# A change to a kernel

A Trainium2 kernel in raw Bass. Each change is traced through the code before it is run; then its result is given, and at the end why.

## The inputs

From the reference program:

~~~python
kernel_name = 'mk_xattn_ffn_d1_seqx_r8_f3c8b1'
~~~

The reference program's inputs, by name, type and shape:

~~~text
x: float32 [64, 64, 256]
ctx_2048: float32 [64, 64, 256]
L0_xattn_Wq: float32 [64, 64]
L0_xattn_bq: float32 [64]
L0_xattn_Wk: float32 [64, 64]
L0_xattn_bk: float32 [64]
L0_xattn_Wv: float32 [64, 64]
L0_xattn_bv: float32 [64]
L0_xattn_Wo: float32 [64, 64]
L0_xattn_bo: float32 [64]
L0_ffn_Wr: float32 [16, 256]
L0_ffn_bias: float32 [16]
L0_ffn_Wg: float32 [16, 256, 128]
L0_ffn_Wu: float32 [16, 256, 128]
L0_ffn_Wd: float32 [16, 128, 256]
L0_ffn_sWg: float32 [256, 128]
L0_ffn_sWu: float32 [256, 128]
L0_ffn_sWd: float32 [128, 256]
~~~

## The kernel

This version passes the check below. Parts that the changes do not touch are left out, as marked.

~~~python
# ... lines 1 to 3 stand in the diff
ALU = mybir.AluOpType
ACT = mybir.ActivationFunctionType
AX = mybir.AxisListType
F32 = mybir.dt.float32
BF16 = mybir.dt.bfloat16
I32 = mybir.dt.int32
class Step:
    def __init__(self, r, i=None, turn=4):
        self.r, self.i, self.turn = r, i, turn
    def batch(self, off=0):
        return self.r + off if self.i is None else self.turn * self.i + (self.r + off)
    def pair(self, off=0):
        h = (self.r + off) // 2
        return h if self.i is None else self.turn // 2 * self.i + h
    def mod(self, n, off=0):
        return (self.r + off) % n
    def odd_pair(self, off=0):
        return (self.r + off) // 2 % 2
# ... lines 22 to 24 left out
    def pairs(self, off, per=1, add=0):
        v = per * ((self.r + off) // 2) + add
        return v if self.i is None else (self.turn // 2 * per) * self.i + v
    def turns(self, off, n, per, add=0):
        v = per * ((self.r + off) // n) + add
        return v if self.i is None else (self.turn // n * per) * self.i + v
    def has(self, off, n=64):
        return self.i is not None or 0 <= self.r + off < n
def wait(eng, sem, value, most=None):
    if isinstance(value, int):
        if most is not None:
            value = min(value, most)
        if value <= 0:
            return
    eng.wait_ge(sem, value)
def xattn_moe(nc, x, ctx_in, w6, bias6, rope, ident_in, w_router, b_router, w_gu, w_down,
              shared_gu, shared_down, counts, below, out):
    NB, C, T = 64, 64, 256
    P = 128
    H, D = 8, 8
    ORDER = (0, 2, 4, 6, 1, 3, 5, 7)
    NP = NB // 2
    PARTS = 3
# ... lines 48 to 50 left out
    EPS = 1e-5
    E, I = 16, 128
    TT = NP
    NS = 80
    ROW = T + 4
    BIG = 1024.0
    REGION = 4224
# ... lines 58 to 65 stand in the diff
    scratch = nc.dram_tensor("parts", (NB, SLOTS, C, T), BF16, kind="Internal").ap()
    with ExitStack() as stack:
# ... lines 68 to 71 left out
        def sem(name):
            return stack.enter_context(nc.semaphore(name))
        X = sb("X", [P, NP, T])
# ... lines 75 to 77 left out
        bias = sb("bias", [P, 6])
# ... lines 79 to 103 left out
        O = sb("O", [P, T])
# ... lines 105 to 108 left out
        mv2 = sb("mv2", [P, 2, 2])
        vv = sb("vv", [P, 2, 4])
        newton = sb("newton", [P, 3])
        ring = sb("ring", [P, RING, ROW])
        xT_all = sb("xT_all", [P, TT, 2, P])
        xTs = [xn[:, i].rearrange("p (c n) -> p c n", c=2) for i in range(2)]
        blank = sb("blank", [P, ROW])[:]
# ... lines 116 to 118 left out
        late = parts_sb[:].bitcast(F32)
        sgu = late[:, 0:512].rearrange("p (c i) -> p c i", c=2)
        sd = late[:, 512:768]
        cnt = sb("cnt", [P, E + TT + NS + E * E])
        low = sb("low", [P, 2, P])
        br = sb("br", [P, E])
        LG = sb("LG", [P, TT * E])
        route_sb = sb("route_sb", [P, 8, W])
        GE, PA, PB, OH0, OH1, MM = [route_sb[:, i] for i in range(6)]
        CU = [route_sb[:, 6 + i] for i in range(2)]
        ix = sb("ix", [P, 2, GROUP])[:]
        m1 = sb("m1", [P, 2, TT])[:]
        slot = sb("slot", [P, 2, TT], I32)
        small = sb("small", [P, 12, E])
        base, total, n_f, end, le, per, ones = [small[:, i] for i in range(7)]
        n_i, fill_at = small[:, 7].bitcast(I32), small[:, 8].bitcast(I32)
# ... lines 135 to 137 left out
        owner, first_row = table[:, 0], table[:, 1]
# ... lines 139 to 143 left out
        sg = work[:, 0:2].rearrange("p a b t -> p a (b t)")
        aT = [work[:, 2 + i].rearrange("p b t -> p (b t)") for i in range(2)]
# ... lines 146 to 153 left out
        bank_a = psum("bank_a")
        bank_b = psum("bank_b")
        tile_bank = (bank_a, bank_b)
        up_bank, mid_bank, down_bank = bank_st, (bank_o, bank_s[2]), bank_s[0:2]
        taken = [((n - 11) % 16 % 3, 1)[(n - 11) % 16 == 15] for n in range(2 * H)]
        S_BANK = (taken[:H], taken[H:])
# ... lines 160 to 203 left out
        s_x2 = sem("s_x2")
# ... lines 205 to 212 stand in the diff
        s_wx = sem("s_wx")
        s_wr = sem("s_wr")
        s_blank = sem("s_blank")
# ... lines 216 to 221 stand in the diff
        s_lge = sem("s_lge")
        s_pos = sem("s_pos")
        s_ex = sem("s_ex")
        s_rt = sem("s_rt")
        s_first = sem("s_first")
        s_fill_at = sem("s_fill_at")
# ... lines 228 to 234 left out
        s_sg = sem("s_sg")
        s_ssi = sem("s_ssi")
        s_sa = sem("s_sa")
        s_sd = sem("s_sd")
        s_sx = sem("s_sx")
# ... lines 240 to 243 left out
        s_a = sem("s_a")
        s_h = sem("s_h")
        s_he = sem("s_he")
        s_d = sem("s_d")
        s_ye = sem("s_ye")
        s_comb = sem("s_comb")
        s_hs = sem("s_hs")
        s_second = sem("s_second")
# ... lines 252 to 257 left out
        DRAIN = 64
        LOOP = None
        def steps(eng, step, first=FIRST, loop=LOOP, last=LAST, turn=4):
# ... lines 261 to 269 left out
        def implied(eng, at, sem_, value):
            if at.i is None:
                wait(eng, sem_, value)
        PAD = 64
# ... lines 274 to 280 stand in the diff
        @block.sync
        def _(sp):
            def load_x(g):
                sp.dma_start(X[:, 4 * g:4 * g + 4, :],
# ... lines 285 to 326 left out
            def step(at):
# ... lines 328 to 366 left out
                if at.has(5):
# ... lines 368 to 370 left out
                    dst = scratch.rearrange("(n b) s c t -> n b c s t", b=2)
                    for half in range(2):
                        to = dst[bass.ds(pair, 1), half:half + 1].rearrange("n b c s t -> (n b c) s t")
                        own = parts[C * half:C * half + C, at.odd_pair(5), qk_]
                        sp.dma_start(to[:, PARTS * qk_:PARTS * qk_ + PARTS], own).then_inc(s_ptw[n], 16)
                        if qk_:
# ... lines 377 to 396 stand in the diff
            sp.wait_ge(s_PV, 2 * NB)
# ... lines 398 to 404 stand in the diff
                    g, m = known(at.batch(3)), at.mod(4, 3)
                    for k in range(2):
                        sp.dma_start(pair_in[:, m, k], res[:, bass.ds(g, 1), k]
# ... lines 408 to 418 left out
        def _(pool):
# ... lines 420 to 426 left out
            nc.gpsimd.memset(blank, 0.0).then_inc(s_blank, 1)
            pool.wait_ge(s_blank, 1)
            nc.gpsimd.iota(blank[:, T:T + 1].bitcast(mybir.dt.int32), pattern=[[0, 1]], base=2 * TT * P,
                           channel_multiplier=1).then_inc(s_blank, 1)
            pool.wait_ge(s_blank, 2)
            nc.gpsimd.memset(ring[:, :, T + 1:ROW], 0.0).then_inc(s_id, 1)
            nc.gpsimd.iota(tile_no[:, 0:1].bitcast(I32), pattern=[[0, 1]], base=0,
# ... lines 434 to 474 stand in the diff
                    wait(pool, s_rope, at.value(1, 7))
# ... lines 476 to 483 left out
                if at.has(2):
# ... lines 485 to 490 left out
                    nc.gpsimd.tensor_tensor(Mb[:, c, 1, :], M[:, c, :], Mb[:, c, 0, :],
                                            ALU.subtract).then_inc(s_msp, 1)
                if at.has(6):
                    p, h = at.odd_pair(6), at.mod(2)
                    wait(pool, s_p2, at.value(1, 7))
                    nc.gpsimd.tensor_tensor(parts[:, p, h, 2, :], rest[:, h], parts[:, p, h, 1, :],
# ... lines 497 to 504 stand in the diff
                        pool.compute_val(at.value(1, -3))
                    apart(pool)
                    wait(pool, s_ye, at.value(1, -3))
                    pool.indirect_dma_start(
# ... lines 509 to 511 left out
                        bounds_check=2 * TT * P - 1, oob_is_err=False).then_inc(s_put[at.mod(8, -4)], 16)
            steps(pool, put, 0, (8, 80), NS + 4, 8)
        @block.scalar
# ... lines 515 to 520 stand in the diff
                    for i in range(1, 4):
                        nc.scalar.activation(Qf[i][PAD:P], Qf[0][PAD:P], ACT.Copy).then_inc(s_padc, 1)
                        nc.scalar.activation(Kf[i][PAD:P], Kf[0][PAD:P], ACT.Copy).then_inc(s_padc, 1)
# ... lines 524 to 526 left out
                for k in range(H):
# ... lines 528 to 532 left out
                    if k == 1 and at.r % 2 == 0 and at.has(6):
                        p, pair = at.odd_pair(6), at.pair(6)
                        act.wait_ge(s_rstd1, 1 if at.i is None and pair < 4 else 2)
                        wait(act, s_proj, at.value(1, 3))
                        apart(act)
                        nc.scalar.activation(xn[:, p, :], X[:, bass.ds(pair, 1), :].rearrange("p a t -> p (a t)"),
                                             ACT.Identity, scale=rstd1[:, bass.ds(pair, 1)],
# ... lines 540 to 550 stand in the diff
                        wait(act, s_mr[m], at.turns(1, 2, 16))
                        nc.scalar.activation(Mt[:, m, :], bank_a[:].bitcast(BF16)[0:4 * H, 0:P], ACT.Copy).then_inc(s_tme, 1)
# ... lines 553 to 562 left out
                    if k == 7 and at.r % 2 == 0 and at.has(-2):
                        wait(act, s_BT, at.pairs(-2, add=1))
                        wait(act, s_WO, at.pairs(-2))
                        nc.scalar.activation(OT[:], bank_b[:, 0:T], ACT.Copy).then_inc(s_BTe, 1)
                    if k == 0 and at.r % 2 == 0 and at.has(-6):
                        wait(act, s_xt, at.pairs(-6, add=1))
# ... lines 569 to 578 stand in the diff
            nc.scalar.activation(prob[:, 0, :], prob[:, 1, :], ACT.Exp).then_inc(s_ex, 1)
            def tile(at, n, base):
                if at.has(0, n):
                    implied(act, at, s_g, at.value(1, base - 1))
                    wait(act, s_t, at.value(1, base + 1))
                    nc.scalar.activation(xTs[at.mod(2)][:], tile_bank[at.mod(2)][:, 0:2 * P]
# ... lines 585 to 607 stand in the diff
            def stats(first, end):
                for p in range(first, end + 1):
                    if p < end:
# ... lines 611 to 617 left out
            def scales(first, end):
# ... lines 619 to 621 left out
                nc.vector.scalar_tensor_tensor(shift1[:, first:end], mv1[:, first:end, 0], -1.0,
                                               rstd1[:, first:end], ALU.mult, ALU.mult).then_inc(s_rstd1, 1)
            stats(0, 4)
            dve.wait_ge(s_w, 48)
            nc.vector.tensor_copy(ident_b[:], ident[:]).then_inc(s_bo, 1)
# ... lines 627 to 633 stand in the diff
                dve.wait_ge(s_rt, done[0])
            def by_expert(t):
# ... lines 636 to 642 stand in the diff
                nc.vector.tensor_scalar(base, cnt[:, 0:E], 1024.0, float(REGION), ALU.add, ALU.mult).then_inc(s_const, 1)
                dve.wait_ge(s_const, 3)
# ... lines 645 to 703 stand in the diff
                if n == 3:
                    op = nc.vector.tensor_copy(n_f, n_i)
                if n == 4:
                    nc.vector.tensor_scalar(per, n_f, -float(P), float(REGION), ALU.mult, ALU.add)
                    op = nc.vector.tensor_tensor_scan(end, ones, n_f, 0.0, ALU.mult, ALU.add)
                if n == 5:
                    op = nc.vector.tensor_scalar(le, end, tile_no[:, 1:2], None, ALU.is_le)
                if n == 6:
                    nc.vector.tensor_reduce(tab_f[:, 2:3], le, AX.X, ALU.add)
                    op = nc.vector.tensor_tensor(per, per, le, ALU.mult)
                if n == 7:
                    nc.vector.tensor_scalar(tab_f[:, 0:1], tab_f[:, 2:3], float(E - 1), None, ALU.min)
                    op = nc.vector.tensor_reduce(tab_f[:, 3:4], per, AX.X, ALU.add)
                if n == 8:
                    op = nc.vector.scalar_tensor_tensor(tab_f[:, 1:2], tile_no[:, 1:2], float(P), tab_f[:, 3:4],
                                                        ALU.mult, ALU.add)
# ... lines 720 to 725 stand in the diff
                    if at.r % 2 == 1 and at.has(-3) and k == 3:
                        wait(dve, s_x2, at.pairs(-3, add=1))
                    if at.r % 2 == 1 and at.has(-3) and k == 4:
                        wait(dve, s_st2, at.pairs(-3, add=1))
# ... lines 730 to 737 left out
                    if k == 2 and at.r % 2 == 1 and at.has(-3):
                        pair = at.pair(-3)
# ... lines 740 to 743 left out
                    if k == 3 and at.r % 2 == 1 and at.has(-3):
                        nc.vector.bn_stats(st2[:], X[:, bass.ds(at.pair(-3), 1), :]
# ... lines 746 to 766 stand in the diff
                            constants()
                        wait(dve, s_lg, at.pairs(-6, add=1))
# ... lines 769 to 779 left out
                    if k == 5 and at.has(-1):
# ... lines 781 to 787 left out
                        half = at.mod(2, -1)
                        if half == 0:
                            wait(dve, s_BT, at.pairs(-1, add=-1))
                        nc.vector.tensor_tensor(
                            On[at.odd_pair(-1)][:, :, C * half:C * half + C]
                            .rearrange("p a (j g e) -> p a j g e", g=2, e=D), o[:, :, :, :, 0:D],
                            rden[:].rearrange("p (a j g o) -> p a j g o", a=2, g=2, o=1)
# ... lines 795 to 823 stand in the diff
                        nc.vector.tensor_tensor(by_expert(Lm), by_expert(LG), over_experts(m1[:, 0, :]),
                                                ALU.subtract).then_inc(s_ex, 1)
                if at.i is None and at.r in rest_of_pairs:
# ... lines 827 to 853 left out
            nc.vector.tensor_tensor(gate[:, 0, :], prob[:, 3, :], prob[:, 0, :], ALU.mult)
            then(nc.vector.tensor_tensor(gate[:, 1, :], prob[:, 1, :], prob[:, 0, :], ALU.mult))
# ... lines 856 to 861 stand in the diff
                    for n in range(4):
                        last = nc.vector.scalar_tensor_tensor(
                            (half_sum[4 * (g % 2) + n], X[:, 4 * g + n, :])[k], pair_in[:, g % 4, k, n, :],
# ... lines 865 to 872 stand in the diff
            pe.wait_ge(s_w, 48)
            nc.tensor.matmul(bank_a[:, 0:1], w[:, 5, :], bias[:, 5:6], start=True, stop=True).then_inc(s_bo, 1)
# ... lines 875 to 878 left out
            def readers(at, bank):
                even = at.r % 2 == 0
                if bank is bank_a:
                    return ((s_tme, at.value(1, 1), NB), (s_On, at.value(1, -1), NB),
                            (s_Ve, at.pairs(0 if even else 1, add=1), NP))
                last, norm = (-4, -8) if even else (-3, -7)
# ... lines 885 to 890 stand in the diff
                if group == 0:
                    wait(pe, s_Ve, at.pairs(0, add=1))
                    wait(pe, s_Oe, at.value(1, 0))
                b = at.mod(2, off)
                for chunk in range(2):
                    for j in range(4):
                        first = 32 * (H * (2 * chunk + b) + 2 * j + group) - (D + 1) * group
# ... lines 898 to 902 left out
            def step(at):
                even = at.r % 2 == 0
                for k in range(H):
# ... lines 906 to 944 left out
                    if even and k == 2 and at.has(-6):
# ... lines 946 to 948 left out
                        for c in range(2):
                            last = nc.tensor.matmul(bank_b[:, 0:E], xT_all[:, at.pair(-6), c, :], wr[:, c, :],
                                                    start=(c == 0), stop=(c == 1))
                        last.then_inc(s_lg, 1)
# ... lines 953 to 959 stand in the diff
                                            ident_b[:]).then_inc(s_TM, 1)
# ... lines 961 to 988 left out
                    if not even and k == 7 and at.has(-5):
                        wait(pe, s_xs, at.pairs(-5, add=1))
                        held(at, bank_b, (s_rope, at.value(1, 7), NB))
                        if at.i is None:
                            wait(pe, s_x2, at.pairs(-3, add=1), NP)
                        for c in range(2):
# ... lines 995 to 1011 stand in the diff
                                                    start=True, stop=True)
                        last.then_inc(s_tabt, 1)
                    n = shared_tile(at, k)
                    if n == 0:
# ... lines 1016 to 1035 stand in the diff
            pe.wait_ge(s_owner, 1)
            def tile(at, n, base, load, gate_up, down):
                if at.has(0, n):
# ... lines 1039 to 1041 left out
                    for c in range(2):
                        last = nc.tensor.transpose(tile_bank[at.mod(2)][:, P * c:P * c + P],
                                                   rows_[:, P * c:P * c + P], ident[:])
                    last.then_inc(s_t, 1)
                if at.has(-1, n):
# ... lines 1047 to 1053 stand in the diff
                        last = nc.tensor.matmul(up_bank[m][:, 0:2 * I], xTs[m][:, c, :], weights(c),
                                                start=(c == 0), stop=(c == 1))
                    last.then_inc(s_g, 1)
                if at.has(-2, n):
                    m = at.mod(2, -2)
                    implied(pe, at, s_he, at.value(1, base - 3))
                    wait(pe, s_a, at.value(1, base - 1))
                    nc.tensor.transpose(mid_bank[m][:, 0:P], ar[m][:], ident[:]).then_inc(s_h, 1)
# ... lines 1062 to 1068 stand in the diff
                    weights = down(at)
                    nc.tensor.matmul(down_bank[m][:, 0:T], aT[m][:, 0:P], weights,
                                     start=True, stop=True).then_inc(s_d, 1)
# ... lines 1072 to 1086 left out
            def expert_of(at, off):
                e = nc.values_load(owner[0:1, bass.ds(at.batch(off), 1)], engines=[mybir.EngineType.PE],
                                   min_val=0, max_val=E - 1,
                                   skip_runtime_bounds_check_because="a count of experts, at most E - 1 by its minimum")
# ... lines 1091 to 1096 stand in the diff
    from concourse.bass_utils import run_bass_kernel_spmd as run
    H, D, T = 8, 8, 256
# ... lines 1099 to 1117 left out
    E, P = 16, 128
# ... lines 1119 to 1133 left out
~~~

## The check

Each version is built for the chip and then run in the instruction-level simulator with its race detector on. The run must end, and the outputs must be finite and agree with the reference within bounds. A version can fail by a data race, a semaphore race, a deadlock, NaN or inf, wrong values, a read of memory that it has not written, or a refusal by the build. The simulator fills memory that was never written with NaN and refuses most reads of bytes that still belong to an earlier tile. The race detector takes semaphore waits and drains, with what follows from them, as order. Queue order serves between TensorE's matmuls and transposes, except in the row-tile case below; on another engine it does not order a compute instruction's write after an earlier compute instruction's read, whatever the distance. It also counts as data races, when nothing orders them, two engines on one PSUM bank and 32-partition quadrant, reads included; two matmuls from different row tiles of one tiling mode into one bank and quadrant; and two Pool instructions in which different Q7 cores both read or both write the same 16 partitions, the cores being counted from each operand's start partition. A wait on an engine's compute instruction covers its earlier compute instructions. Most reads of SBUF or PSUM bytes last written under another tensor's name are refused, padding included.

## Change 1, to the kernel above

~~~diff
--- before.py
+++ after.py
@@ -1,3 +1,4 @@
+import itertools
 from contextlib import ExitStack
 import concourse.bass as bass
 from concourse import mybir
@@ -58,8 +59,19 @@
     BLANK = E * REGION
     RING = 12
     GROUP = 4
+    SIZES = (4,) * 7 + (2, 2)
+    GROUPS = len(SIZES)
     W = GROUP * E
-    ROUTE = 20
+    def first_of(g):
+        return sum(SIZES[:g])
+    def ranked(g, ops):
+        return 1 + sum(16 + n for n in SIZES[:g]) + ops
+    def placed(g, k):
+        return ranked(g, 12 + SIZES[g] + 2 * k + 2)
+    EARLY = 18
+    SPOTS = ((64, 3), (64, 5), (64, 7), (65, 3), (65, 6), (66, 3), (68, 1), (68, 4), (68, 6), (69, 1), (69, 4),
+             (69, 6), (70, 0), (70, 2), (70, 4), (70, 6), (71, 0), (71, 2), (71, 4), (71, 6), (72, 0))
+    LATE_COPY = 28
     slots = nc.dram_tensor("slots", (BLANK + P, ROW), F32, kind="Internal").ap()
     results = nc.dram_tensor("results", (2 * TT * P, T), F32, kind="Internal").ap()
     SLOTS = PARTS + 2 * PARTS - 1
@@ -205,8 +217,6 @@
         s_st2 = sem("s_st2")
         s_guess = sem("s_guess")
         s_nw = sem("s_nw")
-        s_vv = sem("s_vv")
-        s_sh2 = sem("s_sh2")
         s_mv2 = sem("s_mv2")
         s_bo = sem("s_bo")
         s_beff = sem("s_beff")
@@ -216,6 +226,7 @@
         s_fill = sem("s_fill")
         s_id = sem("s_id")
         s_xs = sem("s_xs")
+        s_xc = sem("s_xc")
         s_xt = sem("s_xt")
         s_xte = sem("s_xte")
         s_lg = sem("s_lg")
@@ -274,7 +285,12 @@
         MINUS = -1.0058441162109375
         Qf, Kf = [q.bitcast(F32) for q in Q], [k.bitcast(F32) for k in K]
         def shared_tile(at, k):
-            return 4 * (at.r - DRAIN) + k // 2 if at.r >= DRAIN and k % 2 == 1 else -1
+            return SPOTS.index((at.r, k)) if (at.r, k) in SPOTS else -1
+        def fill_rows(half, engine):
+            _, rows = nc.values_load_multi_w_load_instructions(
+                fill_at[0:1, E // 2 * half:E // 2 * (half + 1)], engines=[engine], min_val=0, max_val=BLANK - P,
+                skip_runtime_bounds_check_because="a region's first row and a count of at most 4096")
+            return rows
         def apart(eng):
             eng.wait_ge(s_w, 48)
         block = stack.enter_context(nc.Block())
@@ -377,20 +393,20 @@
                             sp.dma_start(to[:, 2 * PARTS:SLOTS], own[:, 0:PARTS - 1, :]).then_inc(s_ptw[n], 16)
             steps(sp, step)
             sp.wait_ge(s_fill_at, 1)
-            for e in range(E):
-                row = nc.values_load(fill_at[0:1, e:e + 1], engines=[mybir.EngineType.SP],
-                                     min_val=0, max_val=BLANK - P,
-                                     skip_runtime_bounds_check_because="a region's first row and a count of at most 4096")
+            for row in fill_rows(0, mybir.EngineType.SP):
                 sp.dma_start(slots[bass.ds(row, P), :], blank).then_inc(s_fill, 16)
             def feed(at):
                 if at.has(0, NS):
                     read = known(at.value(1, -7))
-                    row = nc.values_load(first_row[0:1, bass.ds(at.batch(), 1)], engines=[mybir.EngineType.SP],
+                    row = early[at.r] if at.i is None and at.r < 8 else nc.values_load(first_row[0:1, bass.ds(at.batch(), 1)], engines=[mybir.EngineType.SP],
                                          min_val=0, max_val=BLANK,
                                          skip_runtime_bounds_check_because="at most the blank tile's row by its minimum")
                     alone(s_idc, read)
                     sp.dma_start(xg[:, at.mod(8), :], slots[bass.ds(row, P), :]).then_inc(s_xg[at.mod(8)], 16)
             sp.wait_ge(s_owner, 1)
+            _, early = nc.values_load_multi_w_load_instructions(
+                first_row[0:1, 0:8], engines=[mybir.EngineType.SP], min_val=0, max_val=BLANK,
+                skip_runtime_bounds_check_because="at most the blank tile's row by its minimum")
             sp.wait_ge(s_first, 16 * TT)
             sp.wait_ge(s_second, 16 * TT)
             sp.wait_ge(s_fill, 16 * (E + 1))
@@ -398,7 +414,7 @@
             steps(sp, feed, 0, (8, 72), NS, 8)
             for i in range(8):
                 sp.wait_ge(s_put[i], 16 * (NS // 8))
-            res = results[0:2 * TT * P].rearrange("(k g n p) t -> p g k n t", k=2, n=4, p=P)
+            res = results[0:2 * TT * P].rearrange("(k g p n) t -> p g k n t", k=2, n=4, p=P)
             def gather(at):
                 alone(s_comb, at.value(4, 0))
                 if at.has(3, TT // 4):
@@ -434,41 +450,48 @@
                            channel_multiplier=1).then_inc(s_const, 1)
             def number(g, k):
                 first = GROUP * g % RING
-                wait(pool, (s_second, s_first)[k], 16 * GROUP * (g - 2 if k == 0 else g + 1))
-                nc.gpsimd.iota(ring[:, first:first + GROUP, T:T + 1].bitcast(I32), pattern=[[P, GROUP], [0, 1]],
-                               base=TT * P * k + GROUP * P * g, channel_multiplier=1).then_inc(s_id, 1)
+                if GROUP * g < LATE_COPY:
+                    wait(pool, (s_second, s_first)[k], 16 * GROUP * (g - 2 if k == 0 else g + 1))
+                else:
+                    first = (first + GROUP * k) % RING
+                    wait(pool, s_second, 16 * GROUP * (g - 2 + k))
+                nc.gpsimd.iota(ring[:, first:first + GROUP, T:T + 1].bitcast(I32), pattern=[[1, GROUP], [0, 1]],
+                               base=TT * P * k + GROUP * P * g, channel_multiplier=GROUP).then_inc(s_id, 1)
                 pool.wait_ge(s_id, 2 + 2 * g + k)
-            def scatter(k, first, end):
-                pool.wait_ge(s_rt, 1 + ROUTE * (first // GROUP) + (18, 20)[k])
+            def scatter(g, k, first, end):
+                pool.wait_ge(s_rt, placed(g, k))
+                if k == 1 and first >= LATE_COPY:
+                    pool.wait_ge(s_xc, end - LATE_COPY)
                 for n in range(first, end):
+                    row = (n + GROUP * k if n >= LATE_COPY else n) % RING
                     pool.indirect_dma_start(
                         out=slots, out_offset=bass.IndirectOffsetOnAxis(ap=slot[:, k, n:n + 1], axis=0),
-                        in_=ring[:, n % RING, :], in_offset=None).then_inc((s_first, s_second)[k], 16)
+                        in_=ring[:, row, :], in_offset=None).then_inc((s_first, s_second)[k], 16)
             def step(at):
                 g, half = (at.r - 15) // 8, (at.r - 15) % 8 // 2
-                if at.r % 2 == 1 and 0 <= g < TT // GROUP - 2:
+                if at.r % 2 == 1 and 0 <= g < 6:
                     if half % 2 == 0:
                         number(g, half // 2)
                     n = GROUP * g + 2 * (half % 2)
-                    scatter(half // 2, n, n + 2)
+                    scatter(g, half // 2, n, n + 2)
                 if at.r in (63, 65):
-                    g, k = TT // GROUP - 2, (at.r - 63) // 2
-                    number(g, k)
-                    scatter(k, GROUP * g, GROUP * g + GROUP)
+                    k = (at.r - 63) // 2
+                    number(6, k)
+                    scatter(6, k, 24, 28)
+                if at.r == 65:
+                    number(7, 0)
+                    number(7, 1)
+                if at.r == 67:
+                    for k in range(2):
+                        scatter(7, k, 28, 30)
                 if at.r % 2 == 0 and at.has(-4):
                     p = at.odd_pair(-4)
-                    half, y, t = vv[:, p, 1:2], vv[:, p, 3:4], newton[:, 0:1]
+                    y, t = vv[:, p, 3:4], newton[:, 0:1]
                     wait(pool, s_guess, at.pairs(-4, add=1))
-                    n = 0
-                    for _ in range(3):
-                        for dst, a, b, op in ((t, y, y, ALU.mult), (t, t, half, ALU.mult),
-                                              (t, newton[:, 1:2], t, ALU.subtract), (y, y, t, ALU.mult)):
-                            wait(pool, s_nw, at.pairs(-4, 14, n))
-                            nc.gpsimd.tensor_tensor(dst, a, b, op).then_inc(s_nw, 1)
-                            n += 1
-                    wait(pool, s_nw, at.pairs(-4, 14, n))
+                    nc.gpsimd.tensor_tensor(y, vv[:, p, 0:1], newton[:, 1:2], ALU.pow).then_inc(s_nw, 1)
+                    wait(pool, s_nw, at.pairs(-4, 3, 1))
                     nc.gpsimd.tensor_tensor(t, mv2[:, p, 0:1], y, ALU.mult).then_inc(s_nw, 1)
-                    wait(pool, s_nw, at.pairs(-4, 14, n + 1))
+                    wait(pool, s_nw, at.pairs(-4, 3, 2))
                     nc.gpsimd.tensor_tensor(vv[:, p, 0:1], newton[:, 2:3], t, ALU.subtract).then_inc(s_nw, 1)
                 if at.has(6):
                     p, h = at.odd_pair(6), at.mod(2)
@@ -497,8 +520,7 @@
                                             ALU.subtract).then_inc(s_pt, 1)
             steps(pool, step)
             for k in range(2):
-                number(TT // GROUP - 1, k)
-                scatter(k, TT - GROUP, TT)
+                scatter(8, k, 30, 32)
             def put(at):
                 if at.has(-4, NS):
                     if at.i is not None:
@@ -515,6 +537,11 @@
         def _(act):
             act.wait_ge(s_mv1, 4)
             nc.scalar.activation(std1[:, 0:4], mv1[:, 0:4, 1], ACT.Sqrt, bias=eps[:, 0:1]).then_inc(s_std1, 1)
+            fills = []
+            def shared_silu(n):
+                wait(act, s_sa, n - 1)
+                wait(act, s_sg, n + 1)
+                nc.scalar.activation(sg[:, n % 2, 0:I], up_bank[n % 2][:, 0:I], ACT.Silu).then_inc(s_ssi, 1)
             def step(at):
                 if at.i is None and at.r == -5:
                     act.wait_ge(s_pad, 3)
@@ -540,11 +567,15 @@
                                              bias=shift1[:, bass.ds(pair, 1)]).then_inc(s_xn, 1)
                     if k == 6 and at.r % 2 == 0 and at.has(-4):
                         p = at.odd_pair(-4)
-                        wait(act, s_nw, at.pairs(-4, 14, 14))
+                        wait(act, s_nw, at.pairs(-4, 3, 3))
                         wait(act, s_second, at.pairs(-4, 16, 16 - 16 * RING))
                         apart(act)
                         nc.scalar.activation(ring[:, at.pair(-4) % RING, 0:T], X[:, bass.ds(at.pair(-4), 1), :].rearrange("p a t -> p (a t)"),
                                              ACT.Identity, scale=vv[:, p, 3:4], bias=vv[:, p, 0:1]).then_inc(s_xs, 1)
+                        if at.pair(-4) >= LATE_COPY:
+                            act.wait_ge(s_second, 16 * (at.pair(-4) - 7))
+                            nc.scalar.activation(ring[:, (at.pair(-4) + GROUP) % RING, 0:T], X[:, at.pair(-4), :],
+                                                 ACT.Identity, scale=vv[:, p, 3:4], bias=vv[:, p, 0:1]).then_inc(s_xc, 1)
                     if k == 2 and at.has(1):
                         m = at.mod(2, 1)
                         wait(act, s_TM, at.value(1, 2))
@@ -569,10 +600,13 @@
                         nc.scalar.activation(xT_all[:, at.pair(-6)], bank_b[:, 0:2 * P].rearrange("p (c n) -> p c n", c=2),
                                              ACT.Copy).then_inc(s_xte, 1)
                     n = shared_tile(at, k)
-                    if 0 <= n < TT:
-                        wait(act, s_sa, n - 1)
-                        wait(act, s_sg, n + 1)
-                        nc.scalar.activation(sg[:, n % 2, 0:I], up_bank[n % 2][:, 0:I], ACT.Silu).then_inc(s_ssi, 1)
+                    if 0 <= n < EARLY:
+                        shared_silu(n)
+                    if (at.r, k) == (69, 7):
+                        act.wait_ge(s_fill_at, 1)
+                        fills.extend(fill_rows(1, mybir.EngineType.Activation))
+                    if at.r >= 70 and k % 2 == 1 and (at.r - 70) * 4 + k // 2 < E // 2:
+                        act.dma_start(slots[bass.ds(fills[(at.r - 70) * 4 + k // 2], P), :], blank).then_inc(s_fill, 16)
             steps(act, step)
             act.wait_ge(s_ex, 1)
             nc.scalar.activation(Le[:], Lm[:], ACT.Exp).then_inc(s_ex, 1)
@@ -585,23 +619,26 @@
                                          .rearrange("p (c n) -> p c n", c=2), ACT.Copy).then_inc(s_te, 1)
                 if at.has(-3, n):
                     if at.i is None and at.r == 3:
-                        act.wait_ge(s_sd, TT)
+                        act.wait_ge(s_sd, EARLY)
                     implied(act, at, s_d, at.value(1, base - 4))
                     wait(act, s_h, at.value(1, base - 2))
                     nc.scalar.activation(aT[at.mod(2, -3)][:, 0:P], mid_bank[at.mod(2, -3)][:, 0:P],
                                          ACT.Copy).then_inc(s_he, 1)
                 if at.has(-1, n):
                     if at.i is None and at.r == 1:
-                        act.wait_ge(s_sa, TT)
+                        act.wait_ge(s_sa, EARLY)
                     implied(act, at, s_a, at.value(1, base - 2))
                     wait(act, s_g, at.value(1, base))
                     nc.scalar.activation(sg[:, at.mod(2, -1), 0:I], up_bank[at.mod(2, -1)][:, 0:I],
                                          ACT.Silu).then_inc(s_si, 1)
             steps(act, lambda at: tile(at, NS, 0), 0, (8, 80), NS + 3, 8)
+            act.wait_ge(s_a, NS)
+            for n in range(EARLY, TT):
+                shared_silu(n)
         @block.vector
         def _(dve):
             nc.vector.memset(eps[:], EPS)
-            nc.vector.memset(newton[:, 1:2], 1.5)
+            nc.vector.memset(newton[:, 1:2], -0.5)
             nc.vector.memset(newton[:, 2:3], 0.0)
             for piece, fill in ((Qf[0][PAD:P], 0.0), (Kf[0][PAD:MROW], 0.0), (Kf[0][MROW:P], MINUS)):
                 nc.vector.memset(piece, fill).then_inc(s_pad, 1)
@@ -627,7 +664,7 @@
             scales(0, 4)
             dve.wait_ge(s_bo, 2)
             nc.vector.tensor_tensor(beff[:], bank_a[:, 0:1], bias[:, 4:5], ALU.add).then_inc(s_beff, 1)
-            done = [1 + ROUTE * (TT // GROUP)]
+            done = [ranked(GROUPS, 0)]
             def then(ins):
                 done[0] += 1
                 ins.then_inc(s_rt, 1)
@@ -636,7 +673,8 @@
                 return t[:].rearrange("p (n e) -> p n e", e=E)
             def over_experts(v, n=TT):
                 return v.rearrange("p (n o) -> p n o", o=1).to_broadcast([P, n, E])
-            number = cnt[:, 0:E].rearrange("p (o e) -> p o e", o=1).to_broadcast([P, GROUP, E])
+            def numbers(size):
+                return cnt[:, 0:E].rearrange("p (o e) -> p o e", o=1).to_broadcast([P, size, E])
             def constants():
                 nc.vector.memset(ones, 1.0)
                 nc.vector.memset(CU[0][:, 0:E], 0.0).then_inc(s_const, 1)
@@ -645,59 +683,77 @@
                 nc.vector.tensor_copy(tile_no[:, 1:2], tile_no[:, 0:1].bitcast(I32))
                 nc.vector.tensor_copy(CU[0][0:1, 0:E], base[0:1]).then_inc(s_rt, 1)
             def route(g, n):
-                first = GROUP * g
-                tiles = slice(first, first + GROUP)
-                cu = CU[g % 2]
-                position = bank_a[:, 0:W]
+                first, size = first_of(g), SIZES[g]
+                tiles, cols = slice(first, first + size), E * size
+                cu, last = CU[g % 2], n - 12 - size
+                position = bank_a[:, 0:cols]
+                ge, pa, pb, oh0, oh1, mm = (t[:, 0:cols] for t in (GE, PA, PB, OH0, OH1, MM))
                 k, m = n // 6, n % 6
-                logits, chosen = (((LG[:, E * first:E * first + W], OH0), (PA, OH1))[k]) if n < 12 else (None, None)
-                wait(dve, s_rt, 1 + ROUTE * g + n)
+                logits, chosen = ((LG[:, E * first:E * first + cols], oh0), (pa, oh1), (None, None), (None, None))[k]
+                wait(dve, s_rt, ranked(g, n))
                 if n == 0:
-                    wait(dve, s_lge, first + GROUP)
+                    wait(dve, s_lge, first + size)
                 if n < 12 and m == 0:
                     op = nc.vector.tensor_reduce(m1[:, k, tiles], by_expert(logits), AX.X, ALU.max)
                 if n < 12 and m == 1:
-                    op = nc.vector.tensor_tensor(by_expert(GE), by_expert(logits), over_experts(m1[:, k, tiles], GROUP),
+                    op = nc.vector.tensor_tensor(by_expert(ge), by_expert(logits), over_experts(m1[:, k, tiles], size),
                                                  ALU.is_ge)
                 if n < 12 and m == 2:
-                    op = nc.vector.tensor_tensor(by_expert(PB), by_expert(GE), number, ALU.mult)
+                    op = nc.vector.tensor_tensor(by_expert(pb), by_expert(ge), numbers(size), ALU.mult)
                 if n < 12 and m == 3:
-                    op = nc.vector.tensor_reduce(ix[:, k, :], by_expert(PB), AX.X, ALU.min)
+                    op = nc.vector.tensor_reduce(ix[:, k, 0:size], by_expert(pb), AX.X, ALU.min)
                 if n < 12 and m == 4:
-                    op = nc.vector.tensor_tensor(by_expert(chosen), number, over_experts(ix[:, k, :], GROUP), ALU.is_equal)
+                    op = nc.vector.tensor_tensor(by_expert(chosen), numbers(size), over_experts(ix[:, k, 0:size], size),
+                                                 ALU.is_equal)
                 if n == 5:
-                    op = nc.vector.scalar_tensor_tensor(PA, OH0, -3e38, logits, ALU.mult, ALU.add)
+                    op = nc.vector.scalar_tensor_tensor(pa, oh0, -3e38, logits, ALU.mult, ALU.add)
                 if n == 11:
-                    op = nc.vector.tensor_tensor(MM, OH0, OH1, ALU.add)
-                if 12 <= n < 16:
+                    op = nc.vector.tensor_tensor(mm, oh0, oh1, ALU.add)
+                if n >= 12 and last < 0:
                     j = n - 12
-                    to = cu[:, E * j + E:E * j + 2 * E] if j < GROUP - 1 else CU[(g + 1) % 2][:, 0:E]
+                    to = cu[:, E * j + E:E * j + 2 * E] if j < size - 1 else CU[(g + 1) % 2][:, 0:E]
                     op = nc.vector.tensor_tensor(to, cu[:, E * j:E * j + E], MM[:, E * j:E * j + E], ALU.add)
-                if n in (16, 18):
+                if last in (0, 2):
                     wait(dve, s_pos, g + 1)
-                    if g == TT // GROUP - 1:
+                    if g == GROUPS - 1:
                         dve.wait_ge(s_carry, 1)
-                    op = nc.vector.tensor_tensor((PB, GE)[n // 18], position, (OH0, OH1)[n // 18], ALU.mult)
-                if n in (17, 19):
-                    op = nc.vector.tensor_reduce(slot[:, n // 19, tiles], by_expert((PB, GE)[n // 19]), AX.X, ALU.max)
+                    op = nc.vector.tensor_tensor((pb, ge)[last // 2], position, (oh0, oh1)[last // 2], ALU.mult)
+                if last in (1, 3):
+                    op = nc.vector.tensor_reduce(slot[:, last // 2, tiles], by_expert((pb, ge)[last // 2]), AX.X, ALU.max)
                 op.then_inc(s_rt, 1)
+            DUE = {(64, 6): (7, range(0, 3)), (64, 7): (7, range(3, 6)), (65, 5): (7, range(6, 10)),
+                   (65, 7): (7, range(10, 14)), (66, 4): (7, range(14, 16)), (66, 5): (7, range(16, 18)),
+                   (68, 3): (8, range(0, 4)), (68, 5): (8, range(4, 8)), (68, 7): (8, range(8, 12)),
+                   (69, 0): (8, range(12, 14)), (69, 3): (8, range(14, 18))}
             def due(at, k):
                 g, phase = (at.r - 12) // 8, (at.r - 12) % 8
-                if not 0 <= g < TT // GROUP:
+                if (at.r, k) in DUE:
+                    return DUE[at.r, k]
+                if not 0 <= g < 7:
                     return g, ()
                 if phase == 0:
                     return g, range(2 * k - 6, 2 * k - 4) if k >= 3 else ()
-                if g == TT // GROUP - 1:
-                    return g, {(1, 0): (10, 11, 12, 13), (1, 1): (14, 15), (1, 4): (16, 17), (1, 5): (18, 19)}.get((phase, k), ())
                 return g, {(1, 0): (10, 11), (1, 1): (12, 13), (1, 2): (14, 15), (1, 7): (16, 17),
                            (2, 0): (18, 19)}.get((phase, k), ())
+            def shared_products(n, first, end):
+                if first <= n - 1 < end:
+                    j = n - 1
+                    wait(dve, s_sd, j - 1)
+                    wait(dve, s_ssi, j + 1)
+                    nc.vector.tensor_tensor(aT[j % 2][:, 0:P], sg[:, j % 2, 0:I], up_bank[j % 2][:, I:2 * I],
+                                            ALU.mult).then_inc(s_sa, 1)
+                if first <= n - 3 < end:
+                    j = n - 3
+                    wait(dve, s_sd, j + 1)
+                    nc.vector.tensor_tensor(X[:, j, :], X[:, j, :], down_bank[j % 2][:, 0:T],
+                                            ALU.add).then_inc(s_sx, 1)
             def tables(n):
                 wait(dve, s_tab, n)
                 if n == 0:
                     dve.wait_ge(s_carry, 1)
-                    op = nc.vector.tensor_tensor(total, bank_a[:, W:W + E], base, ALU.subtract)
+                    op = nc.vector.tensor_tensor(total, bank_a[:, 256 - E:256], base, ALU.subtract)
                 if n == 1:
-                    nc.vector.tensor_copy(fill_at, bank_a[:, W:W + E]).then_inc(s_fill_at, 1)
+                    nc.vector.tensor_copy(fill_at, bank_a[:, 256 - E:256]).then_inc(s_fill_at, 1)
                     op = nc.vector.tensor_scalar(n_i, total, float(P - 1), None, ALU.add)
                 if n == 2:
                     op = nc.vector.tensor_scalar(n_i, n_i, 7, None, ALU.logical_shift_right)
@@ -720,6 +776,7 @@
                 if n == 9:
                     op = nc.vector.tensor_scalar(tab_f[:, 1:2], tab_f[:, 1:2], float(BLANK), None, ALU.min)
                 op.then_inc(s_tab, 1)
+            TABLES = {(69, 5): (0, 1, 2), (69, 7): (3, 4, 5), (70, 1): (6, 7), (70, 3): (8, 9)}
             rest_of_pairs = {-6: (4, 6), -5: (6, 14), -4: (14, 23), -3: (23, NP)}
             def step(at):
                 for k in range(H):
@@ -746,21 +803,10 @@
                                            .rearrange("p a t -> p (a t)")).then_inc(s_st2, 1)
                     if k == 4 and at.r % 2 == 1 and at.has(-3):
                         nc.vector.bn_aggr(mv2[:, at.odd_pair(-3), :], st2[:]).then_inc(s_mv2, 1)
-                    if k < 3 and at.r % 2 == 0 and at.has(-4):
-                        v = vv[:, at.odd_pair(-4)]
-                        if k == 0:
-                            wait(dve, s_mv2, at.pairs(-4, add=1))
-                            nc.vector.tensor_scalar(v[:, 0:1], mv2[:, at.odd_pair(-4), 1:2], EPS, None,
-                                                    ALU.add).then_inc(s_vv, 1)
-                        if k == 1:
-                            wait(dve, s_vv, at.pairs(-4, add=1))
-                            nc.vector.tensor_scalar(v[:, 1:2], v[:, 0:1], 0.5, None, ALU.mult)
-                            nc.vector.tensor_scalar(v[:, 2:3].bitcast(I32), v[:, 0:1].bitcast(I32), 1, None,
-                                                    ALU.logical_shift_right).then_inc(s_sh2, 1)
-                        if k == 2:
-                            wait(dve, s_sh2, at.pairs(-4, add=1))
-                            nc.vector.tensor_scalar(v[:, 3:4].bitcast(I32), v[:, 2:3].bitcast(I32), -1.0,
-                                                    float(0x5F3759DF), ALU.mult, ALU.add).then_inc(s_guess, 1)
+                    if k == 0 and at.r % 2 == 0 and at.has(-4):
+                        wait(dve, s_mv2, at.pairs(-4, add=1))
+                        nc.vector.tensor_scalar(vv[:, at.odd_pair(-4), 0:1], mv2[:, at.odd_pair(-4), 1:2], EPS, None,
+                                                ALU.add).then_inc(s_guess, 1)
                     if k == 2 and at.r % 2 == 0 and at.has(-6):
                         if at.i is None and at.r == 6:
                             dve.wait_ge(s_wr, 64)
@@ -795,29 +841,16 @@
                             .to_broadcast([P, 2, H // 2, 2, D]),
                             ALU.mult).then_inc(s_On, 1)
                     n = shared_tile(at, k)
-                    if 1 <= n < TT + 1:
-                        j = n - 1
-                        wait(dve, s_sd, j - 1)
-                        wait(dve, s_ssi, j + 1)
-                        nc.vector.tensor_tensor(aT[j % 2][:, 0:P], sg[:, j % 2, 0:I], up_bank[j % 2][:, I:2 * I],
-                                                ALU.mult).then_inc(s_sa, 1)
-                    if 3 <= n < TT + 3:
-                        j = n - 3
-                        wait(dve, s_sd, j + 1)
-                        nc.vector.tensor_tensor(X[:, j, :], X[:, j, :], down_bank[j % 2][:, 0:T],
-                                                ALU.add).then_inc(s_sx, 1)
+                    shared_products(n, 0, EARLY)
                     g, ops = due(at, k)
                     for n in ops:
                         route(g, n)
-                    if (at.r, k) == (69, 6):
-                        tables(0)
-                        tables(1)
-                    if at.r == 70 and k < 8:
-                        tables(2 + k)
-                    if (at.r, k) == (71, 2):
+                    for t in TABLES.get((at.r, k), ()):
+                        tables(t)
+                    if (at.r, k) == (70, 6):
                         dve.wait_ge(s_tabt, 1)
                         nc.vector.tensor_copy(table[:], bank_a[0:1, 2 * P:4 * P].rearrange("p (a n) -> p a n", a=2)).then_inc(s_owner, 1)
-                    if (at.r, k) == (71, 4):
+                    if (at.r, k) == (71, 1):
                         dve.wait_ge(s_PV, 2 * NB)
                         dve.wait_ge(s_BT, NP)
                         nc.vector.tensor_tensor(prob[:, 1, :], m1[:, 1, :], m1[:, 0, :], ALU.subtract)
@@ -856,6 +889,7 @@
             def combine(g):
                 dve.wait_ge(s_y[g % 4], 32 * (g // 4 + 1))
                 wait(dve, s_comb, 4 * (g - 1))
+                dve.wait_ge(s_sx, 4 * g + 4)
                 for k in range(2):
                     if k == 1:
                         dve.wait_ge(s_hs, 4 * g + 4)
@@ -865,8 +899,14 @@
                             gate[:, k, 4 * g + n:4 * g + n + 1], (X[:, 4 * g + n, :], half_sum[4 * (g % 2) + n])[k],
                             ALU.mult, ALU.add)
                         last.then_inc((s_hs, s_comb)[k], 1)
+            dve.wait_ge(s_d, NS)
+            late = iter(range(EARLY + 1, TT + 3))
+            for n in itertools.islice(late, 11):
+                shared_products(n, EARLY, TT)
             for g in range(TT // 4):
                 combine(g)
+                for n in itertools.islice(late, 2):
+                    shared_products(n, EARLY, TT)
         @block.tensor
         def _(pe):
             pe.wait_ge(s_wd, 32)
@@ -885,6 +925,21 @@
                 return ((s_rope, at.value(1, 6), NB), (s_BTe, at.pairs(last, add=1), NP),
                         (s_x2, at.pairs(-4 if even else -5, add=1), NP),
                         (s_xte, at.pairs(norm if even else -7, add=1), NP), (s_lge, at.pairs(norm, add=1), NP))
+            def shared_matmuls(n, first, end):
+                if first <= n < end:
+                    wait(pe, s_sa, n - 1)
+                    wait(pe, s_xte, n + 1)
+                    for u in range(2):
+                        for c in range(2):
+                            last = nc.tensor.matmul(up_bank[n % 2][:, I * u:I * u + I], sgu[:, c, I * u:I * u + I],
+                                                    xT_all[:, n, c, :], start=(c == 0), stop=(c == 1))
+                    last.then_inc(s_sg, 1)
+                if first <= n - 2 < end:
+                    j = n - 2
+                    wait(pe, s_sa, j + 1)
+                    wait(pe, s_sx, j - 1)
+                    nc.tensor.matmul(down_bank[j % 2][:, 0:T], aT[j % 2][:, 0:P], sd[:],
+                                     start=True, stop=True).then_inc(s_sd, 1)
             def values(at, group):
                 off = -group
                 wait(pe, s_exp, at.value(8, 8 * off + 4 * group + 4))
@@ -953,7 +1008,7 @@
                     if k == 2 and at.has(1):
                         wait(pe, s_msp, at.value(1, 2))
                         if at.r % 8 == 6 and at.r >= 14:
-                            wait(pe, s_rt, 1 + ROUTE * ((at.r - 14) // 8) + 19)
+                            wait(pe, s_rt, placed((at.r - 14) // 8, 1) - 1)
                         held(at, bank_a, (s_On, at.value(1, -1), NB) if even else (s_Ve, at.pairs(1, add=1), NP))
                         nc.tensor.transpose(bank_a[:].bitcast(BF16)[0:4 * H, 0:P],
                                             Mb[:, at.mod(2, 1)].rearrange("p a h -> p (a h)"),
@@ -995,17 +1050,18 @@
                             last = nc.tensor.transpose(bank_b[:, P * c:P * c + P],
                                                        ring[:, at.pair(-5) % RING, P * c:P * c + P], ident[:])
                         last.then_inc(s_xt, 1)
-                    g = (at.r - 13) // 8
-                    last_group = g == TT // GROUP - 1
-                    if at.r % 8 == 5 and 0 <= g < TT // GROUP and k == (2 if last_group else 6):
-                        wait(pe, s_rt, 1 + ROUTE * g + 16)
+                    g = {(66, 1): 7, (69, 2): 8}.get((at.r, k), (at.r - 13) // 8 if at.r % 8 == 5 and k == 6 else -1)
+                    if (at.r, k) in ((66, 1), (69, 2)) or 0 <= g < 7:
+                        cols = E * SIZES[g]
+                        wait(pe, s_rt, ranked(g, 12 + SIZES[g]))
                         held(at, bank_a, (s_On, at.value(1, 0), NB))
-                        nc.tensor.matmul(bank_a[:, 0:W], low[:, 0, :], MM, start=True, stop=False)
-                        nc.tensor.matmul(bank_a[:, 0:W], low[:, 1, :], CU[g % 2], start=False, stop=True).then_inc(s_pos, 1)
-                        if last_group:
-                            nc.tensor.matmul(bank_a[:, W:W + E], low[:, 1, :], CU[(g + 1) % 2][:, 0:E],
+                        nc.tensor.matmul(bank_a[:, 0:cols], low[:, 0, :], MM[:, 0:cols], start=True, stop=False)
+                        nc.tensor.matmul(bank_a[:, 0:cols], low[:, 1, :], CU[g % 2][:, 0:cols], start=False,
+                                         stop=True).then_inc(s_pos, 1)
+                        if g == GROUPS - 1:
+                            nc.tensor.matmul(bank_a[:, 256 - E:256], low[:, 1, :], CU[(g + 1) % 2][:, 0:E],
                                              start=True, stop=True).then_inc(s_carry, 1)
-                    if (at.r, k) == (71, 0):
+                    if (at.r, k) == (70, 5):
                         pe.wait_ge(s_tab, 10)
                         for c in range(2):
                             last = nc.tensor.matmul(bank_a[0:1, P * (2 + c):P * (3 + c)], tab_f[:, c:c + 1], ident[:],
@@ -1016,20 +1072,7 @@
                         pe.wait_ge(s_late, 32)
                         pe.wait_ge(s_exp, H * NB)
                         pe.wait_ge(s_red, H * NB)
-                    if 0 <= n < TT:
-                        wait(pe, s_sa, n - 1)
-                        wait(pe, s_xte, n + 1)
-                        for u in range(2):
-                            for c in range(2):
-                                last = nc.tensor.matmul(up_bank[n % 2][:, I * u:I * u + I], sgu[:, c, I * u:I * u + I],
-                                                        xT_all[:, n, c, :], start=(c == 0), stop=(c == 1))
-                        last.then_inc(s_sg, 1)
-                    if 2 <= n < TT + 2:
-                        j = n - 2
-                        wait(pe, s_sa, j + 1)
-                        wait(pe, s_sx, j - 1)
-                        nc.tensor.matmul(down_bank[j % 2][:, 0:T], aT[j % 2][:, 0:P], sd[:],
-                                         start=True, stop=True).then_inc(s_sd, 1)
+                    shared_matmuls(n, 0, EARLY)
             pe.wait_ge(s_bo, 2)
             pe.wait_ge(s_zero, 7)
             steps(pe, step)
@@ -1047,7 +1090,7 @@
                     m = at.mod(2, -1)
                     implied(pe, at, s_te, at.value(1, base))
                     if at.i is None and at.r == 1:
-                        pe.wait_ge(s_sa, TT)
+                        pe.wait_ge(s_sa, EARLY)
                         pe.wait_ge(s_gu, 16 * 8)
                     weights = gate_up(at)
                     for c in range(2):
@@ -1062,7 +1105,7 @@
                 if at.has(-4, n):
                     m = at.mod(2, -4)
                     if at.i is None and at.r == 4:
-                        pe.wait_ge(s_sx, TT)
+                        pe.wait_ge(s_sx, EARLY)
                         pe.wait_ge(s_wx, 16 * 4)
                     implied(pe, at, s_ye, at.value(1, base - 5))
                     implied(pe, at, s_he, at.value(1, base - 3))
@@ -1091,6 +1134,11 @@
                 expert[(at.i is None, at.r + off)] = e
                 return e
             steps(pe, lambda at: tile(at, NS, 0, slot_rows, slot_gate_up, slot_down), 0, (8, 80), NS + 4, 8)
+            pe.wait_ge(s_a, NS)
+            for n in range(EARLY, TT + 2):
+                if n == EARLY + 2:
+                    pe.wait_ge(s_ye, NS)
+                shared_matmuls(n, EARLY, TT)
 def kernel(**inputs):
     import numpy as np
     import concourse.bacc as bacc
~~~

### Trace

1. Inventory, in diff order.
 - `import itertools`; `SIZES`, `ranked`, `placed`, `EARLY`, `SPOTS`, `LATE_COPY`: index helpers for routing and the shared tiles, with routing now in nine groups (seven of 4, two of 2).
 - `s_vv`, `s_sh2` go; `s_xc` comes.
 - `shared_tile` reads `SPOTS`; `fill_rows` loads eight rows at once.
 - SP: half the fills, `early` rows, and a new `results` row order.
 - Pool: `number`, `scatter`, `pow` replacing the Newton steps, tail for group 8.
 - ACT: second ring copy `s_xc`, `shared_silu`, half the fills, late silus.
 - DVE: `newton` constant, sized `route`, `DUE`, `TABLES`, `shared_products`, late shared tiles among `combine`.
 - PE: `shared_matmuls`, position matmuls at (66,1) and (69,2), table at (70,5), late shared tiles.

2. Routing counts. A group of size s runs n = 0..15+s, so 16+s increments, matching `ranked`. Group 0 starts at 1, group 7 at 141, group 8 at 159, end 177 = `done`. The first slot reduce is n = 13+s, so count 14+s: `12 + SIZES[g] + 2`. The second gives 16+s, matching k=1. For size 4, `placed(g, 1) - 1` is rank 19, the old number. `DUE` for group 7 covers 0–3, 3–6, 6–10, 10–14, 14–16, 16–18, all 18 ops; group 8 covers 0–4, 4–8, 8–12, 12–14, 14–18. The counts agree.

3. Does group 7 start before its logits exist? Pair 29 is pair(-6) at r=64; DVE evacuates it at k=2, and group 7 starts at (64,6). Pair 31 comes at r=68 k=2; group 8 starts at (68,3). `wait(dve, s_lge, first + size)` is met.

4. Position matmuls on `bank_a`. (66,1) waits rank 14 of group 7, issued by DVE at (65,7); DVE reads at (66,4). (69,2) waits rank 14 of group 8, from DVE (69,0), and that also covers group 7's bank reads. The transpose that uses `bank_a` at k=2 needs batch(1) below 64, so it stops after r=62 and cannot land between. `held` orders the other listed readers. Group 8's carry goes to columns 240:256, outside 0:32 and outside the table's 256:512; its start flag clears bits, not data, as the Trainium skill says on PSUM, and the position group is already finished on the in-order queue. `CU` alternates by g: group 8 writes CU[1][0:16] after DVE waited `s_pos` 8, so PE has read it. No conflict.

5. Tables. 0–2 at (69,5), 3–5 at (69,7), 6–7 at (70,1), 8–9 at (70,3). PE at (70,5) waits `s_tab` 10; DVE copies at (70,6). ACT waits `s_fill_at` at (69,7), raised at (69,5). Every producer sits at an earlier spot, so no cycle forms.

6. Ring of 12 rows. Pairs 28..31 write rows 4..7, after second scatters of tiles 16..19: pair 28 waits 16·17. The copies take rows 8..11; pair 28 waits 16·21 (tile 20 was row 8), pair 31 waits 16·24 (tile 23). Second scatters of tiles 20, 21 are issued at Pool r=59 and 22, 23 at r=61, while ACT reaches these waits from r=60 on and Pool waits on none of them by then. First scatters of the same rows are covered because `number(g, 1)` waited `s_first` beforehand. `number(7, 0)` rewrites ids in rows 4..7 after 320; `number(7, 1)` rows 8..11 after 384. `s_id` target 2+14 = 16 equals 1 memset plus 15 numberings. The k=1 scatter waits `s_xc` 2, then 4. Ordered.

7. Is the extra read of `vv` by the copy protected? DVE writes `vv[:, 0, 0:1]` for pair 30 at r=64. Copy 28 runs at ACT (60,6); ACT's `xT_all` copy for pair 28 at (62,0) follows it, PE's logits follow that, and DVE waits `s_lg` at r=62. A wait on an ACT instruction covers the earlier ones, so the write is later than the read.

8. Pool normalisation: three increments per pair. `pow` gives (var+eps)^-0.5, with var+eps in `vv` slot 0 by `s_guess`, and `newton[:, 1:2]` set to -0.5 by DVE earlier. The multiply waits 3·pair+1, the subtract 3·pair+2, ACT 3·pair+3. The overwrite of slot 0 comes after `pow` has read it. Operands are fp32 SBUF, legal for Pool in memory terms. Whether `pow` is accepted in a Pool `tensor_tensor`, the Trainium skill does not say; this remains a small risk.

9. Result rows. The iota gives 4096k + 512g + 4p + n; the view `"(k g p n) t"` has the same strides. Blank ids start at 8192 as before. Consistent; no row lands on the wrong token.

10. Fills. SP fills experts 0–7, ACT 8–15 at r=70, 71, k odd: indices 0..7. `blank` is ordered before ACT through Pool's later `s_const` iota, which DVE waited for before raising `s_fill_at`. Each fill stays inside its region: 4096+128 = 4224. `s_fill` reaches 16·17 only when all have landed. Eight loaded rows per engine ask for registers; the allocator is not printed.

11. Early shared tiles. Spot n: PE up n, down n-2; ACT silu n; DVE product n-1, add n-3. With 18 tiles the last down (17) is at spot 19 and the last add at spot 20, (72,0). The old schedule needed n=34 at (72,5), so the step exists. The waits among these name the previous spot or PE→ACT within one; no cycle. The expert guards become `EARLY`, equal to the counts reached: `s_sa`, `s_sd`, `s_sx` all 18.

12. Late shared tiles. PE waits `s_a` 80, then up 18 into `up_bank[0]`; ACT waits `s_a` 80, `s_sg` 19. DVE waits `s_d` 80, so `aT` is free; product 18 waits `s_ssi` 19. PE at n=20 waits `s_ye` 80 before `down_bank[0]`, and `s_sa` 19 before up 20. Middle trip n=24: down 22 waits `s_sa` 23 and `s_sx` 21, both from DVE at n=23 and n=23. Last n=33: down 31 waits `s_sa` 32; DVE n=34 adds it. This drains.

13. `combine` order. DVE consumes n=19..29 first, so `s_sx` is 27; two more per trip leave 32 before combine(6), which needs 28; combine(5) needs 24. Combine(7) needs 32. `dve.wait_ge(s_sx, 4 * g + 4)` never waits on later work of its own queue.

14. Do `sgu`, `sd` and `xT_all` survive the expert phase? `sgu` and `sd` are views of `parts_sb`, `xT_all` its own tensor; expert input goes to `xTs`, a view of `xn`. No printed line writes them later. The definitions of `pair_in` and `half_sum` are left out, so no fault is concluded.

15. Weighing. No printed line gives a race, cycle or wrong index. The riskiest access is the second ring copy in rows 8..11, closed by `act.wait_ge(s_second, 16 * (at.pair(-4) - 7))`. Residual risks are the build's view of `pow` and the register loads, and hidden aliasing. The forecast is a pass.

Verdict before the run: it passes the check (chance of passing: 76 in 100).

### Result

The version failed with a semaphore race.

~~~text
SemaphoreRace: Activation (I-4766) waits for semaphore $204 s_second >= 336, which can be met by Pool (I-2611) (incremented it to 336) and also by Pool (I-2614) (incremented it to 352): on hardware the wait may pass after either.
~~~

## Trying a fix

The message sets Activation's wait for s_second >= 336 against Pool's increments to 336 and 352. The new wait `16 * (at.pair(-4) - 7)` gives 336 for pair 28. Second scatters of tiles 20 and 21 make 336 and 352; `scatter` issues both at Pool r=59 without a wait between, so tile 21's increments can fill the count before tile 20 has been read. The same holds for 352, 368 and 384 against the scatters at r=61. A repair needs counts at the end of a scatter call, with later scatters ordered behind them. Waiting 384 at once would make ACT at r=60 depend on Pool r=61. Pairs 28 and 29 can take 352, pairs 30 and 31 take 384, if Pool waits before scattering from tiles 22 and 24.

~~~diff
--- before.py
+++ after.py
@@ -463,4 +463,6 @@
                 if k == 1 and first >= LATE_COPY:
                     pool.wait_ge(s_xc, end - LATE_COPY)
+                if k == 1 and first in (22, 24):
+                    pool.wait_ge(s_second, 16 * first)
                 for n in range(first, end):
                     row = (n + GROUP * k if n >= LATE_COPY else n) % RING
@@ -574,5 +576,5 @@
                                              ACT.Identity, scale=vv[:, p, 3:4], bias=vv[:, p, 0:1]).then_inc(s_xs, 1)
                         if at.pair(-4) >= LATE_COPY:
-                            act.wait_ge(s_second, 16 * (at.pair(-4) - 7))
+                            act.wait_ge(s_second, 32 * (at.pair(-4) // 2 - 3))
                             nc.scalar.activation(ring[:, (at.pair(-4) + GROUP) % RING, 0:T], X[:, at.pair(-4), :],
                                                  ACT.Identity, scale=vv[:, p, 3:4], bias=vv[:, p, 0:1]).then_inc(s_xc, 1)
~~~

Each ACT count now includes every second scatter issued up to it, and Pool issues the next ones only after 352 or 384, so no uncounted increment can stand in. ACT at r=60 still needs only Pool's r=59 scatters; Pool's two added waits concern DMAs already issued, so no cycle arises. The remaining risk is a second fault behind this one, such as Pool's `pow`, the register loads or a left-out alias. Chance of passing: 74 in 100.

The patched version passed the check.

The run confirms that the waits at 352 and 384, with Pool's waits before tiles 22 and 24, remove the race; it was not run on a chip. This cures the fault. It gives up overlap of second scatters 20 and 21 with 22 and 23. The wait before tile 24 is likely redundant, as `number(6, 1)` waits `s_first` 448; no run tested it alone. "The same holds for 352, 368 and 384" is false for 384, which counts all through r=61. Nor does a repair need counts at the end of a scatter call: a Pool wait between the two scatters of a call would also let 336 stand for tile 20.

## Why change 1 failed

The deciding rule is on the Trainium skill's DMA page: DMAs in flight that share a semaphore can fill the count between them, and only the full total proves that all landed. A chip would therefore be exposed too: early completions of tile 21 could release ACT while tile 20's scatter still reads row 8 (not run). Before the change no copy went to rows 8..11 after those of pairs 20 to 23; pair 28 wrote only row 4, behind 272.

The trace in hindsight. Step 6 went wrong. It matched 336 to tile 20 and ended "Ordered.", as if a multiple of 16 named one scatter. The printed `.then_inc((s_first, s_second)[k], 16)` inside `for n in range(first, end)`, with no wait between trips, showed two DMAs sharing the count. Step 15 repeated the error by offering the faulty wait as the line that closes the riskiest access.

The older wait for pair 28, 16·17 = 272, stands on different ground. `number(5, 1)` first waits `s_first` 384, all first scatters issued by then, the last of them (tiles 20 to 23) after tiles 16 to 19's second ones, and ACT follows through `s_nw`. That is likely why it is not reported. No such later wait covers tiles 20 and 21 at r=60. The patched version orders them in another way: ACT's count is raised to 352, which includes both, and Pool's wait before tile 22 holds back the next increments until both have landed.

To carry over. When a new wait on a semaphore shared by several DMAs is added, compare its value with the total that can have been issued before the wait passes: a smaller value proves nothing about one DMA unless another wait already covers that DMA, or the uncounted ones are issued only after the counted ones have landed or after the wait itself.
